# Graph message-passing layer with edge filters, scatter-added messages and residual output

A Trainium2 kernel in raw Bass, and a series of changes to it. Each change is traced through the code, then its result is given.

The kernel normalizes node features, projects them with `W_in`, and then walks the edges in chunks of `CE` = 512; each engine runs its own copy of the step loop and only semaphore counts order the engines. In the hybrid branch `hybrid_steps` emits peeled turns of `U` = 8 chunks with a known `u`, a `Fori` loop with a symbolic `u`, and a peeled tail. Chunks at positions 3 and 7 of a full turn (`ON_PE`) are summed by PE through `binned_ps`, `binned` and `accT`; the other chunks are loaded into `src_b`, checked for duplicates by DVE and scatter-added to DRAM by Pool. SP issues the loads, ACT evacuates PSUM and evaluates the filter's softplus, and DVE forms messages, one-hots and scatter targets. A flag in `in_order` selects the hybrid branch or a general one, and an output network with a residual follows.

## The inputs

The reference program's inputs, by name, type and shape:

~~~text
x: float32 [6250, 128]
src: int32 [200000]
dst: int32 [200000]
edge_attr_20: float32 [200000, 20]
edge_weight1: float32 [200000, 1]
L0_gnn_W_in: float32 [128, 128]
L0_gnn_W_f1: float32 [20, 128]
L0_gnn_b_f1: float32 [128]
L0_gnn_W_f2: float32 [128, 128]
L0_gnn_b_f2: float32 [128]
L0_gnn_W_o1: float32 [128, 128]
L0_gnn_b_o1: float32 [128]
L0_gnn_W_o2: float32 [128, 128]
L0_gnn_b_o2: float32 [128]
~~~

## The kernel

This version passes the check below. Parts that the changes do not touch are left out, as marked.

~~~python
from contextlib import ExitStack
import math
import concourse.bass as bass
from concourse import mybir
P = 128
T = 4
CE = P * T
W = 42
KW = 3 * W
U = 8
ON_PE = (3, 7)
BINS = 16
CAP = 64
FIRST_PEELED = 3
def gnn_kernel(nc, x, src, dst, edge_attr, cutoff, W_in, W_f1, b_f1, W_f2, b_f2, W_o1, b_o1, W_o2, b_o2, out):
    fp32, bf16, fp16, i32, i16 = (mybir.dt.float32, mybir.dt.bfloat16, mybir.dt.float16, mybir.dt.int32, mybir.dt.int16)
    ALU, ACT, AX = mybir.AluOpType, mybir.ActivationFunctionType, mybir.AxisListType
    N, F = x.shape
    E, RBF = edge_attr.shape
    NCH = -(-E // CE)
    TAIL = E - CE
    REPEATED = (NCH - 1) * CE - TAIL
    assert REPEATED % T == 0 and REPEATED // T in (0, 32, 48, 64, 96) and F == P
    G = -(-NCH // P)
    rows_of = [min(P, NCH - g * P) for g in range(G)]
    NB = -(-N // P)
    NLAST = N - (NB - 1) * P
    NQ = -(-NB // 4)
    EB = 3
    NPC = -(-NB // EB)
    assert NLAST == P or (NB % 4 == 1 and NB % EB == 1)
    ACC_ROWS = -(-(N + P) // (10 * P)) * 10 * P
    LN2 = math.log(2.0)
    NU = NCH // U
    NPE = NU * len(ON_PE)
    NL = NB * P // BINS
    JT = BINS * CAP // P
    PC = 3 * F + 2
    assert NU >= FIRST_PEELED + 2 and NL <= 512 and NPE % 8 == 0
    acc = [nc.dram_tensor(f"acc{t}", (ACC_ROWS, F), fp32, kind="Internal").ap() for t in range(T)]
    xw_parts = nc.dram_tensor("xw_parts", (3, N, F), fp32, kind="Internal").ap()
    src_rows = nc.dram_tensor("src_rows", (NCH, CE), i16, kind="Internal").ap()
    dst_rows = nc.dram_tensor("dst_rows", (NCH, CE), bf16, kind="Internal").ap()
    ctx = ExitStack()
    with ctx:
        def sb(name, shape, dt=fp32):
            return ctx.enter_context(nc.sbuf_tensor(name, shape, dt))
        def sem(name):
            return ctx.enter_context(nc.semaphore(name))
        def high_half(words):
            return words.bitcast(bf16).rearrange("p (n two) -> p n two", two=2)[:, :, 1]
# ... lines 52 to 62 left out
        KA = T * RBF
# ... lines 64 to 105 left out
        ZB = 10
        assert ACC_ROWS // P % ZB == 0
        NZ = ACC_ROWS // P // ZB
# ... lines 109 to 146 left out
        ps_all = ctx.enter_context(nc.psum_tensor("ps", [P, 8, 512], fp32))
# ... lines 148 to 238 left out
        def quad(q):
            b = range(4 * q, min(4 * q + 4, NB))
            return b, (NLAST if b[-1] == NB - 1 and NLAST < P else P)
        def piece(q):
            return range(EB * q, min(EB * q + EB, NB))
        def stores_until(q_end, h):
            return len(range(h, q_end, 2))
        x_pieces = [range(k * NB // 4, (k + 1) * NB // 4) for k in range(4)]
        quads_stored = [len(range(h, NQ, 2)) for h in range(2)]
        ndma = sum(1 for g in range(G) if min(rows_of[g], NCH - 1 - g * P) > 0) + 1
        def known(c):
            return type(c) is int
        def on_pe(u, k):
            return k % U in ON_PE and (not known(u) or 0 <= u * U + k < NU * U)
        def exists(u, k):
            return not known(u) or 0 <= u * U + k < NCH
        def pool_chunk(u, k):
            return exists(u, k) and not on_pe(u, k)
        def pe_until(u, k):
            if known(u):
                return sum(1 for c in range(min(u * U + k + 1, NU * U)) if c % U in ON_PE)
            q, r = divmod(k, U)
            return (u + q) * len(ON_PE) + sum(1 for n in ON_PE if n <= r)
        def pool_until(u, k):
            if known(u):
                return max(0, min(u * U + k + 1, NCH)) - pe_until(u, k)
            q, r = divmod(k, U)
            return (u + q) * (U - len(ON_PE)) + (r + 1 - sum(1 for n in ON_PE if n <= r))
        def wait(eng, semaphore, value):
            if not known(value) or value > 0:
                eng.wait_ge(semaphore, value)
        def after(eng, semaphore, u, k):
            wait(eng, semaphore, u * U + k + 1)
        def after_slot(eng, semaphores, u, k):
            if not known(u) or u * U + k >= 0:
                wait(eng, semaphores[k % 4], (u * (U // 4) + k // 4 + 1) * 16)
        def src_rows_until(u, k):
            if known(u):
                return sum(1 for c in range(k % 4, u * U + k + 1, 4) if c % U not in ON_PE or c >= NU * U)
            q, r = divmod(k, U)
            ours = [n for n in range(k % 4, U, 4) if n not in ON_PE]
            return (u + q) * len(ours) + sum(1 for n in ours if n <= r)
        BINNED_AT = {4: (0,), 5: (1, 2), 6: (3, 4), 7: (5, 6), 8: (7,)}
        def binnings(u, k):
            jobs = []
            for off in sorted(BINNED_AT, reverse=True):
                if (k - off) % U in ON_PE and on_pe(u, k - off):
                    jobs += [(u, k - off, j) for j in BINNED_AT[off]]
            return jobs
        def dense_job(u, k):
            j = (k - 4) % U
            v = (k - 4 - j) // U - 1
            if j >= JT or known(u) and not 0 <= u + v < NU:
                return None
            return u + v, j
        def hybrid_steps(eng, step):
            for k in (-2, -1):
                step(0, k)
            for u in range(FIRST_PEELED):
                for k in range(U):
                    step(u, k)
            with eng.Fori(0, NU - FIRST_PEELED - 1) as turn:
                for k in range(U):
                    step(turn + FIRST_PEELED, k)
            for c in range((NU - 1) * U, max(NCH + 1, NU * U + 4 + JT)):
                step(c // U, c % U)
        def general_steps(eng, step):
            turns = (NCH - 2 - 6) // 4
            for i in range(-2, 6):
                step(i, i % 4)
            with eng.Fori(0, turns) as turn:
                for j in range(4):
                    step(turn * 4 + (6 + j), (6 + j) % 4)
            for i in range(6 + turns * 4, NCH + 1):
                step(i, i % 4)
        def there(c):
            return not known(c) or 0 <= c < NCH
        def past(eng, semaphore, c, per=1):
            if not known(c) or c >= 0:
                eng.wait_ge(semaphore, c * per + per)
        def past_slot(eng, semaphores, c, slot, dmas=1):
            if not known(c) or c >= 0:
                eng.wait_ge(semaphores[slot], (c - slot) * (4 * dmas) + 16 * dmas)
        def both(eng, value_of, hybrid, general):
            eng.wait_ge(s_flag, 1)
            flag = value_of()
            with eng.If(flag == 1):
                hybrid()
            with eng.Else():
                general()
        block = ctx.enter_context(nc.Block())
        @block.sync
        def _(sp):
            def load_nodes(k):
                b = x_pieces[k]
                whole = b if b[-1] < NB - 1 or NLAST == P else b[:-1]
                sp.dma_start(xs[:, whole[0]:whole[-1] + 1, :],
                             x[whole[0] * P:(whole[-1] + 1) * P, :].rearrange("(b p) f -> p b f", p=P)).then_inc(s_xs[k], 16)
                if len(whole) < len(b):
                    sp.dma_start(xs[0:NLAST, NB - 1, :], x[(NB - 1) * P:N, :]).then_inc(s_xs[k], 16)
# ... lines 339 to 356 left out
            def clear(t, k):
                sp.dma_start(acc[t].rearrange("(k p r) f -> k p (r f)", p=P, r=ZB)[k], zeros).then_inc(s_accz, 16)
# ... lines 359 to 361 left out
            def store_rows(semaphore, a, tile):
                for g in range(G):
                    sp.wait_ge(semaphore, g + 1)
                    sp.dma_start(a[g * P:g * P + rows_of[g], :], tile[0:rows_of[g], g, :]).then_inc(s_rows, 16)
# ... lines 366 to 374 left out
            for q in range(NQ):
# ... lines 376 to 381 left out
                if q == 8:
                    store_rows(s_rel, dst_rows, dst_rel)
            assert early + NQ >= len(clears) and NQ > 8
            sp.wait_ge(s_rows, 16 * 2 * G)
            def after_parts():
                for h in range(2):
                    sp.wait_ge(s_parts[h], 16 * 3 * quads_stored[h])
            def edge_rows(c):
                if known(c) and c == NCH - 1:
                    return edge_attr[TAIL:E, :]
                return edge_attr[bass.ds(c * CE, CE), :]
            def hybrid_loads():
                def step(u, k):
                    n, slot = k + 2, (k + 2) % 4
                    if exists(u, n):
                        c = u * U + n
                        after(sp, s_aTp, u, n - 4)
                        sp.sem_inc(s_sp_go, 1)
                        sp.dma_start(attr[:, slot, :], edge_rows(c).rearrange("(p t) k -> p (t k)", t=T)).then_inc(s_attr[slot], 16)
                        after(sp, s_oh, u, n - 4)
                        sp.sem_inc(s_sp_go, 1)
                        sp.dma_start(dst_b[:, slot, :], dst_rows[bass.ds(c, 1), :].to_broadcast([P, CE])).then_inc(s_dstb[slot], 16)
                    if pool_chunk(u, n):
                        wait(sp, s_first, pool_until(u, n - 4))
                        sp.sem_inc(s_sp_go, 1)
                        sp.dma_start(src_b[:, slot, :], src_rows[bass.ds(u * U + n, 1), :].to_broadcast([P, CE])).then_inc(s_srcb[slot], 16)
                    n, slot = k + 1, (k + 1) % 4
                    if exists(u, n):
                        base = sp.value_load(base_row[0:1, bass.ds(u * U + n, 1)], min_val=0, max_val=N - W)
                        after(sp, s_xgp, u, n - 4)
                        sp.sem_inc(s_sp_go, 1)
                        if known(u) and u * U + n == 0:
                            after_parts()
                        sp.dma_start(xwin[0:KW, slot, :], xw_parts[:, bass.ds(base, W), :]).then_inc(s_xwin[slot], 16)
                hybrid_steps(sp, step)
                for t in range(T):
                    sp.wait_ge(s_scat[t], 16 * pool_until(NU, NCH))
            def general_loads():
                after_parts()
                def step(i, m):
                    c, slot = i + 2, (m + 2) % 4
                    if there(c):
                        past(sp, s_aTp, c - 4)
                        sp.dma_start(attr[:, slot, :], edge_rows(c).rearrange("(p t) k -> p (t k)", t=T)).then_inc(s_attr[slot], 16)
                        past(sp, s_first, c - 4)
                        sp.sem_inc(s_sp_go, 1)
                        sp.dma_start(src_b[:, slot, :], src_rows[bass.ds(c, 1), :].to_broadcast([P, CE])).then_inc(s_srcb[slot], 16)
                        past_slot(sp, s_gath, c - 4, slot, T)
                        sp.sem_inc(s_sp_go, 1)
                        ends = dst[TAIL:E] if known(c) and c == NCH - 1 else dst[bass.ds(c * CE, CE)]
                        sp.dma_start(dst_now[:, slot, :], ends.rearrange("(p t) -> p t", t=T)).then_inc(s_dnow[slot], 16)
                general_steps(sp, step)
                for t in range(T):
                    sp.wait_ge(s_scat[t], 16 * NCH)
            sp.wait_ge(s_base, 1)
            both(sp, lambda: sp.value_load(in_order[0:1, 0:1], min_val=0, max_val=1), hybrid_loads, general_loads)
# ... lines 438 to 445 left out
        def _(pool):
# ... lines 447 to 454 left out
            def to_float(k, g):
                return nc.gpsimd.tensor_copy(chunk_f[0:rows_of[g], k, g, :], chunk_i[0:rows_of[g], k, g, :])
            def to_16_bits(k, g):
                return nc.gpsimd.tensor_copy(src_16[0:rows_of[g], g, :].rearrange("c (t p) -> c p t", t=T),
                                             chunk_i[0:rows_of[g], k, g, :].rearrange("c (p t) -> c p t", t=T))
# ... lines 460 to 468 left out
            def scatter(t, slot):
                pool.sem_inc(s_go, 1)
                nc.gpsimd.indirect_dma_start(
                    out=acc[t], out_offset=bass.IndirectOffsetOnAxis(ap=target[:, slot, t:t + 1], axis=0),
                    in_=summed[:, slot, t * F:(t + 1) * F], in_offset=None,
                    compute_op=ALU.add).then_inc(s_scat[t], 16)
            def hybrid_scatters():
                def step(u, k):
                    n = k - 1
                    if pool_chunk(u, n):
                        wait(pool, s_idx, pool_until(u, n))
                        wait(pool, s_s, pool_until(u, n))
                        for t in range(T):
                            wait(pool, s_scat[t], 16 * (pool_until(u, n) - 1))
                            scatter(t, n % 4)
                hybrid_steps(pool, step)
# ... lines 485 to 487 left out
                def step(i, m):
                    c, slot = i + 1, (m + 1) % 4
                    if there(c):
                        past(pool, s_xg, c - 4)
                        past_slot(pool, s_dnow, c, slot)
                        pool.sem_inc(s_go, 1)
                        for t in range(T):
                            nc.gpsimd.indirect_dma_start(
                                out=gathered[:, slot, t, :], out_offset=None, in_=xw_parts[0],
                                in_offset=bass.IndirectOffsetOnAxis(ap=dst_now[:, slot, t:t + 1], axis=0)).then_inc(s_gath[slot], 16)
                    c, slot = i - 1, (m - 1) % 4
                    if there(c):
                        past(pool, s_idx, c)
                        past(pool, s_s, c)
                        for t in range(T):
                            past(pool, s_scat[t], c - 1, 16)
                            scatter(t, slot)
# ... lines 505 to 522 left out
        def _(act):
# ... lines 524 to 532 left out
            def column(j):
                n, g = divmod(j, G)
                r = rows_of[g]
                act.wait_ge(s_colps, j + 1)
                nc.scalar.activation((src_col, cut_col)[n][:, g * P:g * P + r, :],
                                     ps[4 + j % 2][:, 0:T * r].rearrange("p (t c) -> p c t", t=T), ACT.Copy).then_inc(s_col, 1)
            act.wait_ge(s_var, 1)
            nc.scalar.activation(std[:, :], std[:, :], ACT.Sqrt).then_inc(s_std, 1)
# ... lines 541 to 543 left out
            def relu(q):
                blocks, last = quad(q)
                w = (len(blocks) - 1) * P + last
                act.wait_ge(s_tr, q + 1)
                if q >= 2:
                    act.wait_ge(s_xw, q - 1)
                nc.scalar.activation(hT[:, q % 2, 0:w], ps[q % 2][:, 0:w], ACT.Relu).then_inc(s_hT, 1)
            def whole(q):
                blocks, last = quad(q)
                n = len(blocks)
                r = P if n > 1 else last
                act.wait_ge(s_xw, q + 1)
                if q >= 2:
                    act.wait_ge(s_parts[q % 2], 16 * 3 * (q // 2))
                nc.scalar.activation(parts[0:r, q % 2, 0, 0:n, :], ps[2 + q % 2][0:r, 0:n * F].rearrange("p (b f) -> p b f", f=F),
                                     ACT.Copy).then_inc(s_part[0], 1)
            for q in range(NQ + 1):
                if q < NQ:
                    relu(q)
                if q >= 1:
                    whole(q - 1)
            def softplus(z, a, steps, value):
                nc.scalar.activation(a, z, ACT.Abs).then_inc(steps[0], 1)
                act.wait_ge(steps[0], value)
                nc.scalar.activation(a, a, ACT.Exp, scale=-1.0).then_inc(steps[1], 1)
                act.wait_ge(steps[1], value)
                nc.scalar.activation(a, a, ACT.Ln, bias=1.0).then_inc(steps[2], 1)
            def take_binned(u, n, j):
                kk = pe_until(u, n) - 1
                h = ON_PE.index(n % U)
                q = n // U
                wait(act, s_binps, kk * JT + j + 1)
                wait(act, s_dense, (u + q - 1) * JT + j + 1)
                nc.scalar.activation(binned[:, h, j, :], binned_ps[:, 0:PC], ACT.Copy).then_inc(s_binned, 1)
            def hybrid_evacuations():
                def step(u, k):
                    n = k + 2
                    if exists(u, n):
                        after(act, s_aTp, u, n)
                        after(act, s_hp, u, n - 2)
                        nc.scalar.activation(attrT[0:KA, n % 2, :], attrT_ps[0:KA, n % 2 * P:n % 2 * P + P], ACT.Copy).then_inc(s_aT, 1)
                    jobs = binnings(u, k)
                    n = k + 1
                    if exists(u, n):
                        after(act, s_hp, u, n)
                        after(act, s_h, u, n - 2)
                        softplus(hidden_ps, hidden_exp[:, n % 2, :], (s_size, s_exp, s_log), u * U + n + 1)
                    for job in jobs[:1]:
                        take_binned(*job)
                    n = k
                    if exists(u, n):
                        after(act, s_xgp, u, n)
                        after(act, s_msg, u, n - 2)
                        for t in range(T):
                            last = nc.scalar.activation(xg[:, n % 2, t * F:(t + 1) * F], ps[3][:, t * F:(t + 1) * F], ACT.Copy,
                                                        scale=cut_col[:, bass.ds(u * U + n, 1), t])
                        last.then_inc(s_xg, 1)
                    for job in jobs[1:]:
                        take_binned(*job)
                    n = k - 1
                    if pool_chunk(u, n):
                        wait(act, s_sp, pool_until(u, n))
                        for t in range(T):
                            wait(act, s_scat[t], 16 * pool_until(u, n - 4))
                        nc.scalar.activation(summed[:, n % 4, :], ps[4][:, :], ACT.Copy).then_inc(s_s, 1)
                hybrid_steps(act, step)
            def general_evacuations():
                def step(i, m):
                    c = i + 2
                    if there(c):
                        past(act, s_aTp, c)
                        past(act, s_hp, c - 2)
                        nc.scalar.activation(attrT[0:KA, m % 2, :], attrT_ps[0:KA, m % 2 * P:m % 2 * P + P], ACT.Copy).then_inc(s_aT, 1)
                    c, odd = i + 1, (m + 1) % 2
                    if there(c):
                        past(act, s_hp, c)
                        past(act, s_h, c - 2)
                        softplus(hidden_ps, hidden_exp[:, odd, :], (s_size, s_exp, s_log), c + 1)
                    c, slot, odd = i, m, m % 2
                    if there(c):
                        past_slot(act, s_gath, c, slot, T)
                        past(act, s_msg, c - 2)
                        for t in range(T):
                            last = nc.scalar.activation(xg[:, odd, t * F:(t + 1) * F], gathered[:, slot, t, :], ACT.Copy,
                                                        scale=cut_col[:, bass.ds(c, 1), t])
                        last.then_inc(s_xg, 1)
                    c, slot = i - 1, (m - 1) % 4
                    if there(c):
                        past(act, s_sp, c)
                        for t in range(T):
                            past(act, s_scat[t], c - 4, 16)
                        nc.scalar.activation(summed[:, slot, :], ps[4][:, :], ACT.Copy).then_inc(s_s, 1)
                general_steps(act, step)
            act.wait_ge(s_ones, 1)
# ... lines 638 to 654 left out
        def _(dve):
            chain = [0]
            def link(ins):
                chain[0] += 1
                ins.then_inc(s_chain, 1)
                dve.wait_ge(s_chain, chain[0])
            V = nc.vector
# ... lines 662 to 677 left out
            for k, blocks in enumerate(x_pieces):
                dve.wait_ge(s_xs[k], 32 if k == 3 and NLAST < P else 16)
                for b in blocks:
                    r = P if b < NB - 1 else NLAST
# ... lines 682 to 706 left out
            def normalize(q):
                for b in quad(q)[0]:
                    r = P if b < NB - 1 else NLAST
                    last = V.tensor_scalar(normed[0:r, b, :], xs[0:r, b, :], meanvar[0:r, b, 0:1], rstd[0:r, b:b + 1],
                                           ALU.subtract, ALU.mult)
                last.then_inc(s_norm, 1)
            def less_high(q, k):
                blocks, last = quad(q)
                n = len(blocks)
                r = P if n > 1 else last
                dve.wait_ge(s_part[k], q + 1)
                words = parts[0:r, q % 2, k, 0:n, :].rearrange("p b f -> p (b f)")
                V.tensor_tensor(parts[0:r, q % 2, k + 1, 0:n, :].rearrange("p b f -> p (b f)"), words, high_half(words),
                                ALU.subtract).then_inc(s_part[k + 1], 1)
# ... lines 721 to 746 left out
            def bases():
                dve.wait_ge(s_bps, 1)
                V.tensor_copy(base_row[0:1, 0:NCH], ps[6][0:1, 0:NCH]).then_inc(s_base, 1)
                link(V.tensor_reduce(widest[0:1, 0:1], ps[7][0:1, 0:NCH], AX.X, ALU.max))
            def bins():
# ... lines 752 to 778 left out
            def flag():
                dve.wait_ge(s_rank, 2 * T)
                V.scalar_tensor_tensor(place_col[:, :, :].rearrange("p n t -> p t n"), bin_f[:, :, :].rearrange("p n t -> p t n"), float(CAP),
                                       rank[:, :, :], ALU.mult, ALU.add)
                V.tensor_reduce(rank_max[:, :], rank[:, :, :].rearrange("p t n -> p (t n)"), AX.X, ALU.max).then_inc(s_rmax, 1)
                dve.wait_ge(s_rmps, 1)
                link(V.tensor_reduce(widest[0:1, 1:2], ps[7][0:1, 0:P], AX.X, ALU.max))
# ... lines 786 to 810 left out
            if REPEATED:
                V.memset(cut_col[0:REPEATED // T, NCH - 1, :], 0.0).then_inc(s_cut, 1)
            def duplicates(c, slot, same_half):
                V.tensor_tensor(same_half.rearrange("p (t e) -> p t e", t=T),
                                src_b[:, slot, :].rearrange("p (t e) -> p t e", t=T),
                                src_col[:, bass.ds(c, 1), :].rearrange("p o t -> p (o t)").unsqueeze(2).to_broadcast([P, T, P]),
                                ALU.is_equal).then_inc(s_same, 1)
                for t in range(T):
                    last = V.scalar_tensor_tensor(same_earlier[:, t * P:(t + 1) * P], src_b[:, slot, t * P:(t + 1) * P],
                                                  src_col[:, bass.ds(c, 1), t], earlier[:, :],
                                                  ALU.is_equal, ALU.mult, accum_out=n_earlier[:, slot, t:t + 1])
                last.then_inc(s_first, 1)
            def move(slot):
                V.tensor_scalar(moved[:, slot, :], n_earlier[:, slot, :], 0.0, spare_row[:, 0:1], ALU.is_gt, ALU.mult).then_inc(s_moved, 1)
            def aim(c, slot):
                V.tensor_tensor(target[:, slot, :], moved[:, slot, :], src_col[:, bass.ds(c, 1), :].rearrange("p o t -> p (o t)"),
                                ALU.max).then_inc(s_idx, 1)
            def combine(odd):
                V.scalar_tensor_tensor(hidden[:, odd, :], hidden_ps, 0.0, hidden_exp[:, odd, :], ALU.max, ALU.add).then_inc(s_h, 1)
            def hybrid_work():
                def places(u, n, tiles):
                    kk = pe_until(u, n) - 1
                    h = ON_PE.index(n % U)
                    if tiles[0] == 0:
                        wait(dve, s_binps, (kk - 1) * JT)
                    for t in tiles:
                        V.tensor_scalar(place[:, h, t, :], counting[:, :], place_col[:, bass.ds(kk, 1), t], None,
                                        ALU.is_equal).then_inc(s_place, 1)
                def step(u, k):
                    n = k + 1
                    if exists(u, n):
                        after_slot(dve, s_dstb, u, n)
                        after(dve, s_xgp, u, n - 2)
                        V.tensor_scalar(onehot[0:KW, n % 2, :], dst_b[0:KW, n % 4, :], row_in_window[0:KW, 0:1], None,
                                        ALU.is_equal).then_inc(s_oh, 1)
                        after(dve, s_log, u, n)
                        after(dve, s_fp, u, n - 1 - 1)
                        combine(n % 2)
                    n = k
                    if pool_chunk(u, n):
                        wait(dve, s_srcb[n % 4], 16 * src_rows_until(u, n))
                        wait(dve, s_sp, pool_until(u, n - 2))
                        duplicates(u * U + n, n % 4, same[:, n % 2, :])
                    if exists(u, n):
                        after(dve, s_fp, u, n)
                        after(dve, s_xg, u, n)
                        if on_pe(u, n):
                            kk = pe_until(u, n) - 1
                            wait(dve, s_binps, (kk - 1) * JT)
                            V.tensor_tensor(payload[:, ON_PE.index(n % U), :, 0:F], ps[2].rearrange("p (t f) -> p t f", t=T),
                                            xg[:, n % 2, :].rearrange("p (t f) -> p t f", t=T), ALU.mult).then_inc(s_msg, 1)
                            places(u, n, (0, 1))
                        else:
                            V.tensor_tensor(message[:, n % 2, :], ps[2], xg[:, n % 2, :], ALU.mult).then_inc(s_msg, 1)
                    if pool_chunk(u, n):
                        wait(dve, s_first, pool_until(u, n))
                        move(n % 4)
                        wait(dve, s_moved, pool_until(u, n))
                        for t in range(T):
                            wait(dve, s_scat[t], 16 * pool_until(u, n - 4))
                        aim(u * U + n, n % 4)
                    n = k - 1
                    if on_pe(u, n):
# ... lines 874 to 876 left out
                        def top(i):
                            return payload_high[:, h, :, i * F:(i + 1) * F]
                        after(dve, s_msg, u, n)
                        V.tensor_copy(payload[:, h, :, 3 * F:PC], digits[:, bass.ds(kk, 1), :, :].rearrange("p o t d -> p (o t) d"))
                        V.tensor_tensor(middle, whole, top(0), ALU.subtract).then_inc(s_mid, 1)
                        wait(dve, s_mid, kk + 1)
                        V.tensor_tensor(low, middle, top(1), ALU.subtract).then_inc(s_pay, 1)
                    if on_pe(u, k - 2):
                        places(u, k - 2, (2,))
# ... lines 886 to 888 left out
                    if job:
                        v, j = job
                        wait(dve, s_dense, v * JT + j + 1)
                        into = accT[:, 2 * j:2 * j + 2, :]
                        if known(v) and v == 0:
# ... lines 894 to 897 left out
                    if job:
                        v, j = job
                        wait(dve, s_dense, v * JT + j - 1)
                        for r in range(len(ON_PE)):
                            wait(dve, s_binned, (v * len(ON_PE) + r) * JT + j + 1)
                            V.tensor_scalar(in_node[:, j % 2, r, :], counting[:, 0:NL], binned[:, r, j, 3 * F:3 * F + 1],
                                            binned[:, r, j, 3 * F + 1:PC], ALU.subtract, ALU.is_equal).then_inc(s_node, 1)
                hybrid_steps(dve, step)
                dve.wait_ge(s_accT, NU * JT)
            def general_work():
                V.memset(accT, 0.0).then_inc(s_accz_T, 1)
                dve.wait_ge(s_accz_T, 1)
                def step(i, m):
                    c, odd = i + 1, (m + 1) % 2
                    if there(c):
                        past(dve, s_log, c)
                        past(dve, s_fp, c - 2)
                        combine(odd)
                    c, slot, odd = i, m, m % 2
                    if there(c):
                        past_slot(dve, s_srcb, c, slot)
                        past(dve, s_sp, c - 2)
                        duplicates(c, slot, same[:, odd, :])
                        past(dve, s_fp, c)
                        past(dve, s_xg, c)
                        V.tensor_tensor(message[:, odd, :], ps[2], xg[:, odd, :], ALU.mult).then_inc(s_msg, 1)
                        past(dve, s_first, c)
                        move(slot)
                        past(dve, s_moved, c)
                        for t in range(T):
                            past(dve, s_scat[t], c - 4, 16)
                        aim(c, slot)
# ... lines 930 to 955 left out
            def out_hidden(q):
                n, h = len(piece(q)) * P, q % 2
                dve.wait_ge(s_lo1, q + 1)
                if q >= 2:
                    dve.wait_ge(s_o2, q - 1)
                V.scalar_tensor_tensor(hid_o[:, h, 0:n], ps[4 + h][:, 0:n], bo1_negative[:, 0:1], log_o[:, h, 0:n], ALU.max, ALU.add).then_inc(s_o1s, 1)
            def finish(q):
                b, h = piece(q), q % 2
                r = NLAST if b[-1] == NB - 1 else P
                dve.wait_ge(s_o2, q + 1)
                if q >= 2:
                    dve.wait_ge(s_ost[h], 16 * stores_until(q - 1, h))
                V.tensor_tensor(out_sb[0:r, h, 0:len(b), :], ps[6 + h][0:r, 0:len(b) * F].rearrange("p (b f) -> p b f", f=F),
                                xs[0:r, b[0]:b[-1] + 1, :], ALU.add).then_inc(s_o, 1)
# ... lines 970 to 979 left out
        def _(pe):
            MM, TR = nc.tensor.matmul, nc.tensor.transpose
            pe.wait_ge(s_const, 1)
            def tr(q):
# ... lines 984 to 987 left out
                for j, b in enumerate(blocks):
                    r = last if j == len(blocks) - 1 else P
                    ins = TR(ps[q % 2][:, j * P:j * P + r], normed[0:r, b, :], ident[0:r, 0:r])
                ins.then_inc(s_tr, 1)
            def product(q):
                blocks, last = quad(q)
# ... lines 994 to 996 left out
                for j, b in enumerate(blocks):
                    r = last if j == len(blocks) - 1 else P
                    ins = MM(ps[2 + q % 2][0:r, j * F:(j + 1) * F], hT[:, q % 2, j * P:j * P + r], w_in[:, :], start=True, stop=True)
                ins.then_inc(s_xw, 1)
            def column(j):
                n, g = divmod(j, G)
# ... lines 1003 to 1009 left out
                for t in range(T):
                    ins = TR(ps[4 + j % 2][:, t * r:(t + 1) * r],
                             chunk_f[0:r, k, g, :].rearrange("c (p t) -> c t p", t=T)[:, t, :], ident[0:r, 0:r])
                ins.then_inc(s_colps, 1)
            def bases():
                pe.wait_ge(s_diag, 1)
                pe.wait_ge(s_biasr, 1)
                for k in range(2):
                    for g in range(G):
                        r = rows_of[g]
                        ins = MM(ps[6 + k][:, g * P:g * P + r], ones[0:r, :], diag[0:r, g, k, 0:r], start=True, stop=True)
                ins.then_inc(s_bps, 1)
            def ranks(j):
                t, h = divmod(j, 2)
                n = NPE // 4
                pe.wait_ge(s_inbin, t + 1)
                if j == 0:
                    pe.wait_ge(s_col, 2 * G)
                wait(pe, s_rank, j)
                for s in range(2):
                    first = h * (NPE // 2) + s * n
                    for b in range(t + 1):
                        ins = MM(ps[4 + s][:, 0:n * BINS], ones_bf[:, :] if b < t else later_bf[:, :],
                                 in_bin[:, b, first:first + n, :].rearrange("p n b -> p (n b)"), start=(b == 0), stop=(b == t))
                ins.then_inc(s_rkps, 1)
            pe.wait_ge(s_w, 16 * (7 + 2 * T))
            pe.wait_ge(s_shift, 1)
            MM(ps[6][:, 0:F], ones[:, :], w_f2[:, :], start=True, stop=True)
            MM(ps[6][:, F:2 * F], bo1_less_ln2[:, :], w_o2[:, :], start=True, stop=True).then_inc(s_bias, 1)
            for j in range(2 * G):
                column(j)
# ... lines 1041 to 1051 left out
            def transposed_attr(slot, odd):
                TR(attrT_ps[0:KA, odd * P:odd * P + P], attr[:, slot, :], ident[:, :]).then_inc(s_aTp, 1)
            def hidden_product(odd):
                for t in range(T):
                    ins = MM(hidden_ps[:, t * P:(t + 1) * P], w_f1[:, t, :], attrT[0:KA + 1, odd, :], start=True, stop=True)
                ins.then_inc(s_hp, 1)
            def filter_product(odd):
                MM(ps[2], ones_bf[:, :], bf2_parts[:, :, :].rearrange("p t f -> p (t f)"), start=True, stop=False, skip_group_check=True)
                for t in range(T):
                    ins = MM(ps[2][:, t * F:(t + 1) * F], hidden[:, odd, t * P:(t + 1) * P], w_f2[:, :],
                             start=False, stop=(t == T - 1), skip_group_check=True)
                ins.then_inc(s_fp, 1)
            def same_product(odd):
                for t in range(T):
                    ins = MM(ps[4][:, t * F:(t + 1) * F], same[:, odd, t * P:(t + 1) * P], message[:, odd, t * F:(t + 1) * F],
                             start=True, stop=True)
                ins.then_inc(s_sp, 1)
            payload_high = payload.rearrange("p h t c -> p (h t c)").bitcast(bf16).rearrange(
                "p (h t c two) -> p h t c two", h=2, t=T, two=2)[:, :, :, :, 1]
            def bin_up(u, n, j):
                kk = pe_until(u, n) - 1
                h = ON_PE.index(n % U)
                if j == 0:
                    wait(pe, s_pay, kk + 1)
                    wait(pe, s_place, T * (kk + 1))
                wait(pe, s_binned, kk * JT + j)
                for t in range(T):
                    ins = MM(binned_ps[:, 0:PC], place[:, h, t, j * P:(j + 1) * P], payload_high[:, h, t, :],
                             start=(t == 0), stop=(t == T - 1))
                ins.then_inc(s_binps, 1)
            def hybrid_products():
                def step(u, k):
                    n = k + 2
                    if exists(u, n):
                        after_slot(pe, s_attr, u, n)
                        after(pe, s_aT, u, n - 1)
                        transposed_attr(n % 4, n % 2)
                    n = k + 1
                    if exists(u, n):
                        after(pe, s_aT, u, n)
                        after(pe, s_h, u, n - 1)
                        hidden_product(n % 2)
                    job = dense_job(u, k)
                    if job:
                        v, j = job
                        wait(pe, s_node, (v * JT + j + 1) * len(ON_PE))
                        wait(pe, s_accT, v * JT + j)
                        for h in range(len(ON_PE)):
                            for i in range(3):
                                for r in range(2):
                                    rows = slice(r * CAP, (r + 1) * CAP)
                                    ins = MM(ps[6 + r][:, 0:NL], binned[rows, h, j, i * F:(i + 1) * F], in_node[rows, j % 2, h, :],
                                             start=(h == 0 and i == 0), stop=(h == len(ON_PE) - 1 and i == 2))
                        ins.then_inc(s_dense, 1)
                    jobs = binnings(u, k)
                    for job in jobs[:1]:
                        bin_up(*job)
                    n = k
                    if exists(u, n):
                        after(pe, s_oh, u, n)
                        after_slot(pe, s_xwin, u, n)
                        after(pe, s_xg, u, n - 1)
                        for t in range(T):
                            ins = MM(ps[3][:, t * F:(t + 1) * F], onehot[0:KW, n % 2, t * P:(t + 1) * P],
                                     high_half(xwin[0:KW, n % 4, :]), start=True, stop=True)
                        ins.then_inc(s_xgp, 1)
                        after(pe, s_h, u, n)
                        after(pe, s_msg, u, n - 1)
                        filter_product(n % 2)
                    for job in jobs[1:]:
                        bin_up(*job)
                    n = k - 1
                    if pool_chunk(u, n):
                        wait(pe, s_same, pool_until(u, n))
                        after(pe, s_msg, u, n)
                        wait(pe, s_s, pool_until(u, n) - 1)
                        same_product(n % 2)
                hybrid_steps(pe, step)
            def general_products():
                def step(i, m):
                    c, slot, odd = i + 2, (m + 2) % 4, m % 2
                    if there(c):
                        past_slot(pe, s_attr, c, slot)
                        past(pe, s_aT, c - 1)
                        transposed_attr(slot, odd)
                    c, odd = i + 1, (m + 1) % 2
                    if there(c):
                        past(pe, s_aT, c)
                        past(pe, s_h, c - 1)
                        hidden_product(odd)
                    c, odd = i, m % 2
                    if there(c):
                        past(pe, s_h, c)
                        past(pe, s_msg, c - 1)
                        filter_product(odd)
                    c, odd = i - 1, (m - 1) % 2
                    if there(c):
                        past(pe, s_same, c)
                        past(pe, s_msg, c)
                        past(pe, s_s, c - 1)
                        same_product(odd)
                general_steps(pe, step)
            both(pe, lambda: pe.value_load(in_order[0:1, 0:1], min_val=0, max_val=1), hybrid_products, general_products)
            for q in range(NPC + 2):
                if q < NPC:
# ... lines 1157 to 1160 left out
                    for j in range(n):
                        ins = TR(ps[2 + h][:, j * P:(j + 1) * P], total[:, h, j * F:(j + 1) * F], ident[:, :])
                    ins.then_inc(s_tp, 1)
                if 1 <= q < NPC + 1:
                    k, h = q - 1, (q - 1) % 2
                    n = len(piece(k)) * P
                    pe.wait_ge(s_t, k + 1)
                    if k >= 2:
                        pe.wait_ge(s_o1s, k - 1)
                    MM(ps[4 + h][:, 0:n], w_o1[:, :], totalT[:, h, 0:n], start=True, stop=True).then_inc(s_o1, 1)
                if q >= 2:
                    k, h = q - 2, q % 2
# ... lines 1173 to 1175 left out
                    for j in range(len(piece(k))):
                        ins = MM(ps[6 + h][:, j * F:(j + 1) * F], hid_o[:, h, j * P:(j + 1) * P], w_o2[:, :], start=True, stop=True)
                    ins.then_inc(s_o2, 1)
_INS = ['x', 'src', 'dst', 'edge_attr_20', 'edge_weight1', 'L0_gnn_W_in', 'L0_gnn_W_f1', 'L0_gnn_b_f1', 'L0_gnn_W_f2',
        'L0_gnn_b_f2', 'L0_gnn_W_o1', 'L0_gnn_b_o1', 'L0_gnn_W_o2', 'L0_gnn_b_o2']
def kernel(**inputs):
# ... lines 1182 to 1187 left out
    for name in _INS:
        a = _np.ascontiguousarray(inputs[name])
        arrays[f"in_{name}_dram"] = a
        args.append(nc.dram_tensor(f"in_{name}_dram", a.shape, _mybir.dt.from_np(a.dtype), kind="ExternalInput").ap())
    shape = arrays["in_x_dram"].shape
    args.append(nc.dram_tensor("out_dram", shape, _mybir.dt.float32, kind="ExternalOutput").ap())
# ... lines 1194 to 1197 left out
~~~

## The check

Each version is built for the chip and then run in the instruction-level simulator with its race detector on. The run must end, and the outputs must be finite and agree with the reference within bounds. A version can fail by a data race (a PSUM bank conflict among them), a semaphore race, a deadlock, NaN or inf, wrong values, a read of memory that it has not written, or a refusal by the build. The simulator fills memory that was never written with NaN and refuses most reads of bytes that still belong to an earlier tile.

## Change 1, to the kernel above

~~~diff
--- before.py
+++ after.py
@@ -275,9 +275,7 @@
         def src_rows_until(u, k):
             if known(u):
                 return sum(1 for c in range(k % 4, u * U + k + 1, 4) if c % U not in ON_PE or c >= NU * U)
-            q, r = divmod(k, U)
-            ours = [n for n in range(k % 4, U, 4) if n not in ON_PE]
-            return (u + q) * len(ours) + sum(1 for n in ours if n <= r)
+            return u * (U // 4) + k // 4 + 1
         BINNED_AT = {4: (0,), 5: (1, 2), 6: (3, 4), 7: (5, 6), 8: (7,)}
         def binnings(u, k):
             jobs = []
@@ -286,9 +284,9 @@
                     jobs += [(u, k - off, j) for j in BINNED_AT[off]]
             return jobs
         def dense_job(u, k):
-            j = (k - 4) % U
+            j = (k - 4) % JT
             v = (k - 4 - j) // U - 1
-            if j >= JT or known(u) and not 0 <= u + v < NU:
+            if known(u) and not 0 <= u + v < NU:
                 return None
             return u + v, j
         def hybrid_steps(eng, step):
@@ -300,7 +298,7 @@
             with eng.Fori(0, NU - FIRST_PEELED - 1) as turn:
                 for k in range(U):
                     step(turn + FIRST_PEELED, k)
-            for c in range((NU - 1) * U, max(NCH + 1, NU * U + 4 + JT)):
+            for c in range((NU - 1) * U, (NU + 1) * U + 4 + JT):
                 step(c // U, c % U)
         def general_steps(eng, step):
             turns = (NCH - 2 - 6) // 4
~~~

The symbolic branch of `src_rows_until` becomes a closed form, `dense_job` takes `j` modulo `JT` without its bound test, and the peeled tail of `hybrid_steps` runs to a later end. Two things are to be checked: whether every added tail step issues no instruction or unmatched wait on any engine, and whether `src_rows_until` and `dense_job` return their former values wherever they are called.

`NCH + 1` is at most `NU * U + 8`, so the tail used to end at `NU * U + 12`; it now ends at `NU * U + 20`, eight steps more. Blocks under `exists` or `pool_chunk` look at chunk c - 1 or later, at least `NU * U + 11`, beyond `NCH`. `binnings` looks back 8, to `NU * U + 4` or later, where `on_pe` is false. PE's `dense_job(u, k)` gives `u + v` equal to `NU` throughout (v = -1 in turn `NU + 1`, v = -2 in turn `NU + 2`), hence None. Job positions are one-to-one, and DVE's closing `dve.wait_ge(s_accT, NU * JT)` with PE's `s_node` waits already consumed all `NU * JT` jobs, so DVE has none left either. The added steps are empty.

`JT` is 16 * 64 // 128 = 8, equal to `U`, so `% JT` yields the same j, and the dropped test `j >= JT` was always false. `src_rows_until` is called symbolically with n from 0 to 7 outside 3 and 7. Its old form gave 2u + 1 for n below 4 and 2u + 2 above; the closed form gives the same.

Verdict: it passes the check.

Result: the version passed the check.

## Change 2, on top of change 1

~~~diff
--- before.py
+++ after.py
@@ -11,7 +11,7 @@
 ON_PE = (3, 7)
 BINS = 16
 CAP = 64
-FIRST_PEELED = 3
+FIRST_PEELED = 2
 def gnn_kernel(nc, x, src, dst, edge_attr, cutoff, W_in, W_f1, b_f1, W_f2, b_f2, W_o1, b_o1, W_o2, b_o2, out):
     fp32, bf16, fp16, i32, i16 = (mybir.dt.float32, mybir.dt.bfloat16, mybir.dt.float16, mybir.dt.int32, mybir.dt.int16)
     ALU, ACT, AX = mybir.AluOpType, mybir.ActivationFunctionType, mybir.AxisListType
~~~

`FIRST_PEELED` drops from 3 to 2, so turn 2 of `hybrid_steps` runs inside `Fori` with a symbolic `u`. Two things are to be checked: whether the waits that turn 2 takes in symbolic form ask for the same counts as the known form, and whether every slice of `accT` is first written through the `known(v) and v == 0` branch.

Turn 2 covers steps 16 to 23, and its helpers look back at most to `k - 8`, chunk 8. There `pe_until` in symbolic form agrees with the count: u = 2, k = -5 gives 2 * (2 - 1) + 1 = 3, the chunks 3, 7 and 11. `pool_until` takes the complement, and `after` and `after_slot` use one formula for both forms, with positive counts. The waits of turn 2 are unchanged.

`dense_job` yields j = k - 4 with v = u - 1 from k = 4 on, and j = k + 4 with v = u - 2 below. Jobs of v = 0 therefore have j = 0 to 3 in turn 1 and j = 4 to 7 at k = 0 to 3 of turn 2.

In turn 2 `u` is now the loop's value, so `known(v) and v == 0` is false although v equals 0. The slices from `accT[:, 8:10, :]` to `accT[:, 14:16, :]` miss their first-write branch. PE restarts `ps[6 + r]` for each job with `start=(h == 0 and i == 0)`, so sums across turns live in `accT`, and the other branch adds to it. `V.memset(accT, 0.0)` stands in `general_work`, the other arm. DVE reads unwritten memory.

Verdict: it reads memory that it has not written, or goes out of bounds.

Result: the version read memory that it had not written, or went out of bounds.

~~~text
RuntimeError: Attempt to read data for sbuf tensor region1 (id: 36) accessed memory that's partially uninitialized
~~~

## Change 3, to the kernel above

~~~diff
--- before.py
+++ after.py
@@ -272,12 +272,6 @@
         def after_slot(eng, semaphores, u, k):
             if not known(u) or u * U + k >= 0:
                 wait(eng, semaphores[k % 4], (u * (U // 4) + k // 4 + 1) * 16)
-        def src_rows_until(u, k):
-            if known(u):
-                return sum(1 for c in range(k % 4, u * U + k + 1, 4) if c % U not in ON_PE or c >= NU * U)
-            q, r = divmod(k, U)
-            ours = [n for n in range(k % 4, U, 4) if n not in ON_PE]
-            return (u + q) * len(ours) + sum(1 for n in ours if n <= r)
         BINNED_AT = {4: (0,), 5: (1, 2), 6: (3, 4), 7: (5, 6), 8: (7,)}
         def binnings(u, k):
             jobs = []
@@ -588,8 +582,6 @@
                         after(act, s_hp, u, n)
                         after(act, s_h, u, n - 2)
                         softplus(hidden_ps, hidden_exp[:, n % 2, :], (s_size, s_exp, s_log), u * U + n + 1)
-                    for job in jobs[:1]:
-                        take_binned(*job)
                     n = k
                     if exists(u, n):
                         after(act, s_xgp, u, n)
@@ -598,8 +590,13 @@
                             last = nc.scalar.activation(xg[:, n % 2, t * F:(t + 1) * F], ps[3][:, t * F:(t + 1) * F], ACT.Copy,
                                                         scale=cut_col[:, bass.ds(u * U + n, 1), t])
                         last.then_inc(s_xg, 1)
-                    for job in jobs[1:]:
-                        take_binned(*job)
+                    for v, n, j in jobs:
+                        kk = pe_until(v, n) - 1
+                        h = ON_PE.index(n % U)
+                        wait(act, s_binps, kk * JT + j + 1)
+                        wait(act, s_dense, (pe_until(v, n - U) + len(ON_PE) - 1) // len(ON_PE) * JT - JT + j + 1 if known(v)
+                             else (v + n // U) * JT - JT + j + 1)
+                        nc.scalar.activation(binned[:, h, j, :], binned_ps[:, 0:PC], ACT.Copy).then_inc(s_binned, 1)
                     n = k - 1
                     if pool_chunk(u, n):
                         wait(act, s_sp, pool_until(u, n))
@@ -848,7 +845,8 @@
                         combine(n % 2)
                     n = k
                     if pool_chunk(u, n):
-                        wait(dve, s_srcb[n % 4], 16 * src_rows_until(u, n))
+                        if not known(u) or u * U + n >= 0:
+                            wait(dve, s_srcb[n % 4], 16 * ((u * U + n - n % 4) // 4 + 1) if known(u) else 16 * (u * (U // 4) + n // 4 + 1))
                         wait(dve, s_sp, pool_until(u, n - 2))
                         duplicates(u * U + n, n % 4, same[:, n % 2, :])
                     if exists(u, n):
@@ -1103,9 +1101,17 @@
                                     ins = MM(ps[6 + r][:, 0:NL], binned[rows, h, j, i * F:(i + 1) * F], in_node[rows, j % 2, h, :],
                                              start=(h == 0 and i == 0), stop=(h == len(ON_PE) - 1 and i == 2))
                         ins.then_inc(s_dense, 1)
-                    jobs = binnings(u, k)
-                    for job in jobs[:1]:
-                        bin_up(*job)
+                    for v, n, j in binnings(u, k):
+                        kk = pe_until(v, n) - 1
+                        h = ON_PE.index(n % U)
+                        if j == 0:
+                            wait(pe, s_pay, kk + 1)
+                            wait(pe, s_place, T * (kk + 1))
+                        wait(pe, s_binned, kk * JT + j)
+                        for t in range(T):
+                            ins = MM(binned_ps[:, 0:PC], place[:, h, t, j * P:(j + 1) * P], payload_high[:, h, t, :],
+                                     start=(t == 0), stop=(t == T - 1))
+                        ins.then_inc(s_binps, 1)
                     n = k
                     if exists(u, n):
                         after(pe, s_oh, u, n)
@@ -1118,8 +1124,6 @@
                         after(pe, s_h, u, n)
                         after(pe, s_msg, u, n - 1)
                         filter_product(n % 2)
-                    for job in jobs[1:]:
-                        bin_up(*job)
                     n = k - 1
                     if pool_chunk(u, n):
                         wait(pe, s_same, pool_until(u, n))
~~~

`src_rows_until` gives way to an inline count, and each step's binning jobs run together, before the `s_xgp` products on PE and after the `xg` activations on ACT. Two things are to be checked: whether the new `s_srcb` count is reached for every pool chunk, tail included, and whether PE's `s_binned` waits can be met before that step's `s_xgp` increment.

Slot 3 of `src_b` is loaded only past `NU * U`: chunks 3 modulo 4 below that are on PE. When the remainder of `NCH` modulo `U` exceeds 3, chunk `NU * U + 3` brings `s_srcb[3]` to 16, while the inline count asks 16 * (2 * NU + 1). That wait cannot be met, but it lies at step `NU * U + 3`, at least 43. Slots 0 to 2 match.

At step 7, `BINNED_AT` gives the single job j = 0 of chunk 3, and ACT's copy brings `s_binned` to 1. At step 8, offset 5 gives j = 1 and j = 2, with `kk` = 0. PE runs j = 1 on `s_binned` 1, then for j = 2 waits for 2, all before the step's `s_xgp` increment. The second increment is ACT's copy of j = 1, now behind the `xg` activations of chunk 8.

Those wait in `after(act, s_xgp, u, n)` for 9. PE has made 8 such increments, and the ninth stands after j = 2. The Trainium skill, "TensorE: Matmul & The Clock Gate", states that matmuls start in program order. PE and ACT hold each other at step 8, long before the tail.

Verdict: it deadlocks.

Result: the version deadlocked.

~~~text
DeadlockException: Deadlock detected!
simulate(): machine quiescent with 13 timeline(s) still parked — deadlock:
  Core 0: PE waits for ACT, ACT waits for PE.
  The program has branches, so an instruction said to be still to come may never run.
  Core 0: PE is stuck at I-8812 (Matmult, kernel.py:1112): binned_ready (Sem197) is 1 and must be >= 2. ACT I-3598 (Activation, kernel.py:599) would add 1, but comes 5 instructions after I-3592, where ACT is stuck; 78 more instructions would add to it.
  Core 0: ACT is stuck at I-3592 (EventSemaphore, just before kernel.py:590): xg_in_psum (Sem187) is 8 and must be >= 9. PE I-8822 (Matmult, kernel.py:1121) would add 1, but comes 8 instructions after I-8812, where PE is stuck; 38 more instructions would add to it.
[cut]
~~~

## Change 4, on top of change 1

~~~diff
--- before.py
+++ after.py
@@ -586,8 +586,6 @@
                         after(act, s_hp, u, n)
                         after(act, s_h, u, n - 2)
                         softplus(hidden_ps, hidden_exp[:, n % 2, :], (s_size, s_exp, s_log), u * U + n + 1)
-                    for job in jobs[:1]:
-                        take_binned(*job)
                     n = k
                     if exists(u, n):
                         after(act, s_xgp, u, n)
@@ -596,8 +594,13 @@
                             last = nc.scalar.activation(xg[:, n % 2, t * F:(t + 1) * F], ps[3][:, t * F:(t + 1) * F], ACT.Copy,
                                                         scale=cut_col[:, bass.ds(u * U + n, 1), t])
                         last.then_inc(s_xg, 1)
-                    for job in jobs[1:]:
-                        take_binned(*job)
+                    for v, n, j in jobs:
+                        kk = pe_until(v, n) - 1
+                        h = ON_PE.index(n % U)
+                        wait(act, s_binps, kk * JT + j + 1)
+                        wait(act, s_dense, (pe_until(v, n - U) + len(ON_PE) - 1) // len(ON_PE) * JT - JT + j + 1 if known(v)
+                             else (v + n // U) * JT - JT + j + 1)
+                        nc.scalar.activation(binned[:, h, j, :], binned_ps[:, 0:PC], ACT.Copy).then_inc(s_binned, 1)
                     n = k - 1
                     if pool_chunk(u, n):
                         wait(act, s_sp, pool_until(u, n))
~~~

On ACT, all of a step's copies from `binned_ps` to `binned` now follow the `xg` activations, inlined with a rewritten `s_dense` count. Two things are to be checked: whether PE can reach the step's `s_xgp` increment without an `s_binned` increment that ACT now makes after it, and whether the rewritten `s_dense` count equals that of `take_binned` in known and symbolic form.

PE still runs `jobs[:1]` before the `s_xgp` products and `jobs[1:]` after `filter_product`. At step 8 the jobs are j = 1 and j = 2 of chunk 3, with `kk` = 0. PE's first job needs `s_binned` at 1, which ACT's copy of j = 0 gave in step 7, so PE goes on to raise `s_xgp` to 9. ACT's `xg` activations wait for that 9, then ACT copies j = 1, whose `s_binps` count of 2 PE has already issued. Only afterwards does PE's j = 2 need `s_binned` at 2. Every step with two jobs has this form: the first job rests on copies of earlier steps, the second on a copy behind an `s_xgp` already sent or, past `NCH`, behind none. PE's dense job j of turn v, at step (v + 1) * 8 + 4 + j, rests through `s_node` on copies up to j of that turn's chunk at position 7, which `BINNED_AT` puts in an earlier step.

For a PE chunk of turn w, `take_binned` asked for (w - 1) * 8 + j + 1. In known form, `pe_until(v, n - U)` is 2w - 1 at position 3 and 2w at position 7; adding 1 and halving gives w in both, and for w = 0 it gives 0. The symbolic `(v + n // U) * JT - JT + j + 1` is the old expression expanded. The `s_dense` order protecting `binned` therefore stands.

Verdict: it passes the check.

Result: the version passed the check.

## Change 5, on top of change 4

~~~diff
--- before.py
+++ after.py
@@ -11,7 +11,7 @@
 ON_PE = (3, 7)
 BINS = 16
 CAP = 64
-FIRST_PEELED = 3
+FIRST_PEELED = 2
 def gnn_kernel(nc, x, src, dst, edge_attr, cutoff, W_in, W_f1, b_f1, W_f2, b_f2, W_o1, b_o1, W_o2, b_o2, out):
     fp32, bf16, fp16, i32, i16 = (mybir.dt.float32, mybir.dt.bfloat16, mybir.dt.float16, mybir.dt.int32, mybir.dt.int16)
     ALU, ACT, AX = mybir.AluOpType, mybir.ActivationFunctionType, mybir.AxisListType
@@ -272,10 +272,6 @@
         def after_slot(eng, semaphores, u, k):
             if not known(u) or u * U + k >= 0:
                 wait(eng, semaphores[k % 4], (u * (U // 4) + k // 4 + 1) * 16)
-        def src_rows_until(u, k):
-            if known(u):
-                return sum(1 for c in range(k % 4, u * U + k + 1, 4) if c % U not in ON_PE or c >= NU * U)
-            return u * (U // 4) + k // 4 + 1
         BINNED_AT = {4: (0,), 5: (1, 2), 6: (3, 4), 7: (5, 6), 8: (7,)}
         def binnings(u, k):
             jobs = []
@@ -394,7 +390,6 @@
                     if exists(u, n):
                         c = u * U + n
                         after(sp, s_aTp, u, n - 4)
-                        sp.sem_inc(s_sp_go, 1)
                         sp.dma_start(attr[:, slot, :], edge_rows(c).rearrange("(p t) k -> p (t k)", t=T)).then_inc(s_attr[slot], 16)
                         after(sp, s_oh, u, n - 4)
                         sp.sem_inc(s_sp_go, 1)
@@ -407,7 +402,6 @@
                     if exists(u, n):
                         base = sp.value_load(base_row[0:1, bass.ds(u * U + n, 1)], min_val=0, max_val=N - W)
                         after(sp, s_xgp, u, n - 4)
-                        sp.sem_inc(s_sp_go, 1)
                         if known(u) and u * U + n == 0:
                             after_parts()
                         sp.dma_start(xwin[0:KW, slot, :], xw_parts[:, bass.ds(base, W), :]).then_inc(s_xwin[slot], 16)
@@ -566,13 +560,6 @@
                 nc.scalar.activation(a, a, ACT.Exp, scale=-1.0).then_inc(steps[1], 1)
                 act.wait_ge(steps[1], value)
                 nc.scalar.activation(a, a, ACT.Ln, bias=1.0).then_inc(steps[2], 1)
-            def take_binned(u, n, j):
-                kk = pe_until(u, n) - 1
-                h = ON_PE.index(n % U)
-                q = n // U
-                wait(act, s_binps, kk * JT + j + 1)
-                wait(act, s_dense, (u + q - 1) * JT + j + 1)
-                nc.scalar.activation(binned[:, h, j, :], binned_ps[:, 0:PC], ACT.Copy).then_inc(s_binned, 1)
             def hybrid_evacuations():
                 def step(u, k):
                     n = k + 2
@@ -849,7 +836,8 @@
                         combine(n % 2)
                     n = k
                     if pool_chunk(u, n):
-                        wait(dve, s_srcb[n % 4], 16 * src_rows_until(u, n))
+                        if not known(u) or u * U + n >= 0:
+                            wait(dve, s_srcb[n % 4], 16 * ((u * U + n - n % 4) // 4 + 1) if known(u) else 16 * (u * (U // 4) + n // 4 + 1))
                         wait(dve, s_sp, pool_until(u, n - 2))
                         duplicates(u * U + n, n % 4, same[:, n % 2, :])
                     if exists(u, n):
@@ -1069,17 +1057,6 @@
                 ins.then_inc(s_sp, 1)
             payload_high = payload.rearrange("p h t c -> p (h t c)").bitcast(bf16).rearrange(
                 "p (h t c two) -> p h t c two", h=2, t=T, two=2)[:, :, :, :, 1]
-            def bin_up(u, n, j):
-                kk = pe_until(u, n) - 1
-                h = ON_PE.index(n % U)
-                if j == 0:
-                    wait(pe, s_pay, kk + 1)
-                    wait(pe, s_place, T * (kk + 1))
-                wait(pe, s_binned, kk * JT + j)
-                for t in range(T):
-                    ins = MM(binned_ps[:, 0:PC], place[:, h, t, j * P:(j + 1) * P], payload_high[:, h, t, :],
-                             start=(t == 0), stop=(t == T - 1))
-                ins.then_inc(s_binps, 1)
             def hybrid_products():
                 def step(u, k):
                     n = k + 2
@@ -1104,9 +1081,17 @@
                                     ins = MM(ps[6 + r][:, 0:NL], binned[rows, h, j, i * F:(i + 1) * F], in_node[rows, j % 2, h, :],
                                              start=(h == 0 and i == 0), stop=(h == len(ON_PE) - 1 and i == 2))
                         ins.then_inc(s_dense, 1)
-                    jobs = binnings(u, k)
-                    for job in jobs[:1]:
-                        bin_up(*job)
+                    for v, n, j in binnings(u, k):
+                        kk = pe_until(v, n) - 1
+                        h = ON_PE.index(n % U)
+                        if j == 0:
+                            wait(pe, s_pay, kk + 1)
+                            wait(pe, s_place, T * (kk + 1))
+                        wait(pe, s_binned, kk * JT + j)
+                        for t in range(T):
+                            ins = MM(binned_ps[:, 0:PC], place[:, h, t, j * P:(j + 1) * P], payload_high[:, h, t, :],
+                                     start=(t == 0), stop=(t == T - 1))
+                        ins.then_inc(s_binps, 1)
                     n = k
                     if exists(u, n):
                         after(pe, s_oh, u, n)
@@ -1119,8 +1104,6 @@
                         after(pe, s_h, u, n)
                         after(pe, s_msg, u, n - 1)
                         filter_product(n % 2)
-                    for job in jobs[1:]:
-                        bin_up(*job)
                     n = k - 1
                     if pool_chunk(u, n):
                         wait(pe, s_same, pool_until(u, n))
~~~

`FIRST_PEELED` becomes 2, two `s_sp_go` increments go, the `s_srcb` count and binning helpers are inlined, and PE runs each step's binning jobs before its `s_xgp` products. Two things are to be checked: whether each `accT` slice is first written through the `known(v) and v == 0` branch, and whether PE's `s_binned` waits can be met before that step's `s_xgp` increment.

`dense_job` yields v = u - 2 and j = k + 4 for k below 4, so v = 0 with j = 4 to 7 belongs to turn 2, steps 16 to 19. With `FIRST_PEELED = 2` that turn has a symbolic `u`, `known(v)` is false, and those `accT` slices miss their first-write branch. The inline `s_srcb` count is a further fault: for a chunk `NU * U + 3`, slot 3 has one load, 16, against 16 * (2 * NU + 1). Both lie behind step 8.

At step 8 `binnings` returns j = 1 and j = 2 of chunk 3, `kk` = 0, and PE now runs both before `s_xgp`. Step 7's copy of j = 0 left `s_binned` at 1, enough for j = 1. For j = 2 PE needs 2, which ACT's copy of j = 1 supplies.

ACT makes that copy after the `xg` activations, and these wait in `after(act, s_xgp, u, n)` for 9. PE has sent 8; the ninth follows j = 2 in its program. PE waits for ACT and ACT for PE, so PE does not reach turn 2's dense jobs or the tail.

Verdict: it deadlocks.

Result: the version deadlocked.

~~~text
DeadlockException: Deadlock detected!
simulate(): machine quiescent with 13 timeline(s) still parked — deadlock:
  Core 0: PE waits for ACT, ACT waits for PE.
  The program has branches, so an instruction said to be still to come may never run.
  Core 0: PE is stuck at I-7954 (Matmult, kernel.py:1092): binned_ready (Sem197) is 1 and must be >= 2. ACT I-3194 (Activation, kernel.py:590) would add 1, but comes 5 instructions after I-3188, where ACT is stuck; 62 more instructions would add to it.
  Core 0: ACT is stuck at I-3188 (EventSemaphore, just before kernel.py:581): xg_in_psum (Sem187) is 8 and must be >= 9. PE I-7964 (Matmult, kernel.py:1101) would add 1, but comes 8 instructions after I-7954, where PE is stuck; 30 more instructions would add to it.
[cut]
~~~
